# A change to a kernel

A Trainium2 kernel in raw Bass. Each change is traced through the code before it is run; then its result is given, and at the end why.

## The inputs

From the reference program:

~~~python
kernel_name = 'mk_conv_preact_d2_conv_nchw256_d2b389'
~~~

The reference program's inputs, by name, type and shape:

~~~text
x: float32 [4, 256, 128, 128]
L0_conv_w_qkv: float32 [256, 768]
L0_conv_w_out: float32 [256, 256]
L0_conv_bias_table: float32 [441, 4]
L1_conv_running_mean: float32 [256]
L1_conv_running_var: float32 [256]
L1_conv_weight: float32 [256]
L1_conv_bias: float32 [256]
L1_conv_source_rate: float32 []
~~~

## The kernel

This version passes the check below. Parts that the changes do not touch are left out, as marked.

~~~python
import concourse.bass as bass
from concourse import mybir
from contextlib import ExitStack
def conv_preact_kernel(nc, x, w_qkv, w_out, bias_table, running_mean, running_var, weight, bias,
                       source_rate, out):
    f32, f32r = mybir.dt.float32, mybir.dt.float32r
    ALU, ACT, AX = mybir.AluOpType, mybir.ActivationFunctionType, mybir.AxisListType
    NIMG, CH, H, W = x.shape
    P = 128
    KC = CH // P
    HEADS, WIN, MAXN = 4, 4, 5
    DH = CH // HEADS
    PIX = WIN * WIN
    TOK = NIMG * PIX
    HP = HEADS // 2
    STRIPS = H // WIN
    STEPS_PER_STRIP = 4
    WPS = W // WIN // STEPS_PER_STRIP
    WP = WPS // 2
    NT = WPS * TOK
    NSTEP = STRIPS * STEPS_PER_STRIP
# ... lines 22 to 28 stand in the diff
    GROUP = CH // 32
    GN_EPS, BN_EPS, CL_EPS = 1e-5, 1e-5, 1e-5
    QSCALE = float(DH) ** -0.5
    NREL = 2 * WIN - 1
    x_bk = x.rearrange("b (k p) h w -> (b k) p (h w)", p=P)
    x_strips = [x[:, k * P:(k + 1) * P, :, :].rearrange("b p (s r) w -> s p b (r w)", r=WIN)
                for k in range(KC)]
    out_strips = [out[:, k * P:(k + 1) * P, :, :].rearrange("b p (s r) w -> s p b (r w)", r=WIN)
                  for k in range(KC)]
    x1_dram = nc.dram_tensor("x1_strips", [STRIPS, P, STRIP], f32, kind="Internal").ap()
    rel_c = nc.dram_tensor("rel_c", [(2 * MAXN - 1) * NREL, PIX * HEADS], f32, kind="Internal").ap()
    rel_rc = nc.dram_tensor("rel_rc", [2 * MAXN - 1, PIX, PIX * HEADS], f32, kind="Internal").ap()
    ctx = ExitStack()
    with ctx:
        def sb(name, shape, dt=f32):
            return ctx.enter_context(nc.sbuf_tensor(name, shape, dt))
        def pb(name, shape):
            return ctx.enter_context(nc.psum_tensor(name, shape, f32))
        def sem(name):
# ... lines 48 to 55 stand in the diff
        v_sb = [v_all[:, i, :, :] for i in range(STEPS_PER_STRIP)]
# ... lines 57 to 68 stand in the diff
        ones = sb("ones", [P, P])
        stats = sb("stats", [P, BK, NCHUNK, 6])
        mv = sb("mv", [P, BK, 2])
        rmax = sb("rmax", [P, 2, WP * HEADS])
        rsum = sb("rsum", [P, 2, WP * HEADS])
        rinv = sb("rinv", [P, 2, WP * HEADS])
        gsc = sb("gsc", [P, BK])
        gsh = sb("gsh", [P, BK])
        fin_a = sb("fin_a", [P, BK])
# ... lines 78 to 85 stand in the diff
        ps_c = pb("ps_c", [P, 1024])
        w_loaded, par_loaded = sem("w_loaded"), sem("par_loaded")
        relc_done, relrc_done, bias_loaded = sem("relc_done"), sem("relrc_done"), sem("bias_loaded")
        consts_ready, pads_ready = sem("consts_ready"), sem("pads_ready")
        w_hi_ready, w_lo_ready = sem("w_hi_ready"), sem("w_lo_ready")
        pool_chain = sem("pool_chain")
        p0_loaded = [sem(f"p0_loaded{i}") for i in range(SLOTS)]
        p0_stats = sem("p0_stats")
        small = sem("small")
# ... lines 95 to 100 stand in the diff
        q_evac, k_evac, v_evac = sem("q_evac"), sem("k_evac"), sem("v_evac")
        biased, max_ready, shifted, exp_done = sem("biased"), sem("max_ready"), sem("shifted"), sem("exp_done")
        sum_ready, inv_ready, norm_done = sem("sum_ready"), sem("inv_ready"), sem("norm_done")
        pt_ready, o_evac, olo_ready, res_done = sem("pt_ready"), sem("o_evac"), sem("olo_ready"), sem("res_done")
        x1_stats, x1_stored = sem("x1_stats"), sem("x1_stored")
        p2_loaded = [sem(f"p2_loaded{i}") for i in range(SLOTS2)]
        p2_stored = [sem(f"p2_stored{i}") for i in range(SLOTS2)]
        fin_done = sem("fin_done")
        def steps(eng, body, peeled=1):
# ... lines 110 to 117 left out
            for g in range(3):
                body(STRIPS, g, lambda lag, g=g: lag > g)
        def slot(eng, i, n):
            return i % n if isinstance(i, int) else eng.snap(i & (n - 1))
        def xs_at(s, k, lo, n):
            v = xs[:, s:s + 1, :] if isinstance(s, int) else xs[:, bass.ds(s, 1), :]
            v = v.rearrange("p a f -> p (a f)")
            return v[:, k * NIMG * ROW + lo:k * NIMG * ROW + lo + n]
# ... lines 126 to 137 stand in the diff
            return r * SLOTS2 + (s - SLOTS)
        block = ctx.enter_context(nc.Block())
        @block.sync
        def _(sp):
            def piece(t, q):
                return x_bk[t:t + 1, :, q * STRIP:(q + 1) * STRIP] if isinstance(t, int) else \
                    x_bk[bass.ds(t, 1), :, q * STRIP:(q + 1) * STRIP]
            for q in range(SLOTS):
                sp.dma_start(xs[:, q, :], piece(0, q).rearrange("a p f -> p (a f)")).then_inc(p0_loaded[q], 16)
            with sp.Fori(1, BK) as t:
                read = [sp.snap(t * SLOTS + (q + 1 - SLOTS)) for q in range(SLOTS)]
                for q in range(SLOTS):
                    sp.wait_ge(p0_stats, read[q])
                    sp.dma_start(xs[:, q, :], piece(t, q).rearrange("a p f -> p (a f)")).then_inc(p0_loaded[q], 16)
            sp.dma_start(wf[:, :, 0:3 * CH], w_qkv.rearrange("(k p) n -> p k n", p=P)).then_inc(w_loaded, 16)
            sp.dma_start(wf[:, :, 3 * CH:4 * CH], w_out.rearrange("(k p) n -> p k n", p=P)).then_inc(w_loaded, 16)
            def load(i, s):
                for k in range(KC):
                    src = x_strips[k][i:i + 1] if isinstance(i, int) else x_strips[k][bass.ds(i, 1)]
                    v = xs[:, s:s + 1, :] if isinstance(s, int) else xs[:, bass.ds(s, 1), :]
                    v = v.rearrange("p a f -> p (a f)")[:, k * NIMG * ROW:(k + 1) * NIMG * ROW]
                    sp.dma_start(v.rearrange("p (b f) -> p b f", b=NIMG),
                                 src.rearrange("a p b f -> p (a b) f")).then_inc(x_loaded, 16)
            for i in range(SLOTS - 1):
                sp.wait_ge(p0_stats, (BK - 1) * SLOTS + i + 1)
                if i:
                    sp.wait_ge(x_loaded, 32 * i)
                load(i, i)
            sp.wait_ge(p0_stats, BK * SLOTS)
            sp.wait_ge(x_loaded, 32 * (SLOTS - 1))
            load(SLOTS - 1, SLOTS - 1)
            def store(m, s):
                dst = x1_dram[m:m + 1] if isinstance(m, int) else x1_dram[bass.ds(m, 1)]
                v = xs[:, s:s + 1, :] if isinstance(s, int) else xs[:, bass.ds(s, 1), :]
                sp.dma_start(dst.rearrange("a p f -> p (a f)"), v.rearrange("p a f -> p (a f)")).then_inc(x1_stored, 16)
# ... lines 173 to 179 stand in the diff
                sp.wait_ge(x1_stored, stored)
                sp.wait_ge(x_loaded, loaded)
                load(ahead, s)
            def fetch(m, s):
                for k in range(KC):
# ... lines 185 to 196 stand in the diff
                written = sp.snap(r * 32)
                for s in range(SLOTS2):
                    sp.wait_ge(p2_stored[s], written)
                    fetch(strips[s], s)
            for s in range(P2_REST):
                sp.wait_ge(p2_stored[s], 32 * (P2_FULL + 1))
                fetch(p2_strip(P2_FULL + 1, s), s)
        @block.gpsimd
        def _(pool):
            pool.memset(ident[:], 0.0).then_inc(pool_chain, 1)
            pool.memset(gmat[:], 1.0 / GROUP).then_inc(pool_chain, 1)
            pool.memset(ones[:], 1.0).then_inc(consts_ready, 1)
# ... lines 209 to 216 left out
                               pattern=[[GROUP, P // GROUP], [0, GROUP]], channel_multiplier=-1).then_inc(consts_ready, 1)
            pool.memset(kbd[:], 0.0).then_inc(pads_ready, 1)
            pool.memset(ptbd[:], 0.0).then_inc(pads_ready, 1)
            pool.wait_ge(w_hi_ready, 1)
            pool.tensor_tensor(wlo[:], wf[:], whi[:], ALU.subtract).then_inc(w_lo_ready, 1)
# ... lines 222 to 228 stand in the diff
                if ok(1):
                    pool.wait_ge(max_ready, n)
                    j = (g - 1) % 2
                    p3 = prob[j].rearrange("p w h t -> p (w h) t")
                    pool.tensor_tensor(p3, p3, rmax[:, j, :].unsqueeze(2).broadcast_to([P, WP * HEADS, TOK]),
                                       ALU.subtract).then_inc(shifted, 1)
                if ok(-1):
                    pool_i, pool_g = (i, g + 1) if g + 1 < STEPS_PER_STRIP else (i + 1, 0)
                    low_part(pool_i, pool_g, n + 1)
                if ok(1):
                    pool.wait_ge(inv_ready, n)
                    pool.tensor_tensor(p3, p3, rinv[:, j, :].unsqueeze(2).broadcast_to([P, WP * HEADS, TOK]),
                                       ALU.mult).then_inc(norm_done, 1)
            steps(pool, body)
        @block.scalar
        def _(act):
            for n, v in enumerate((running_mean, running_var, weight, bias)):
                for k in range(KC):
                    act.dma_start(prm[:, n, k:k + 1], v[k * P:(k + 1) * P].unsqueeze(1)).then_inc(par_loaded, 16)
            act.dma_start(rate[:, 0:1], source_rate.broadcast_to([P, 1])).then_inc(par_loaded, 16)
            TE, F = HEADS, PIX * HEADS
            for c1 in range(WIN):
                src = bass.AP(bias_table.tensor, (c1 + WIN - 1) * TE,
# ... lines 252 to 254 left out
            act.wait_ge(relc_done, 16 * WIN)
            for r1 in range(WIN):
                for c1 in range(WIN):
                    src = bass.AP(rel_c.tensor, (r1 + WIN - 1) * F + c1 * WIN * TE,
# ... lines 259 to 262 left out
            for half in range(2):
                for f1 in range(NIMG):
                    src = bass.AP(rel_rc.tensor, (f1 + MAXN - 1) * PIX * F, [[F, PIX], [-PIX * F, NIMG], [1, F]])
                    q0 = half * TOK + f1 * PIX
                    act.dma_start(bias_kh[q0:q0 + PIX].rearrange("p (f t) h -> p f (t h)", f=NIMG), src)\
# ... lines 268 to 290 stand in the diff
                if ok(-STEPS_PER_STRIP):
                    if g == 0:
                        act.wait_ge(x_loaded, i * 32 + 64)
                        if not isinstance(i, int) or i > 0:
                            act.wait_ge(xhi_ready, i * STEPS_PER_STRIP)
                            act.wait_ge(xlo_ready, i * STEPS_PER_STRIP)
                    nxt = i + 1 if isinstance(i, int) else act.snap(i + 1)
# ... lines 298 to 305 stand in the diff
                if ok(0):
                    act.wait_ge(q_done, n + 1)
                    act.activation(q_sb[:].rearrange("p a t -> p (a t)"), ps_a0[:], ACT.Copy, scale=QSCALE).then_inc(q_evac, 1)
                    if ok(-1):
                        if g + 1 < STEPS_PER_STRIP:
                            high_part(i, g + 1)
# ... lines 312 to 314 left out
                    for hh in range(2):
                        rows = slice(hh * DH, (hh + 1) * DH)
                        ins = act.activation(kbd[rows, :, :, hh, :].rearrange("p a w t -> p (a w) t"),
                                             ps_a1[rows, :].rearrange("p (aw t) -> p aw t", t=TOK), ACT.Copy)
                    ins.then_inc(k_evac, 1)
                if ok(1):
                    act.wait_ge(shifted, n)
                    p2 = prob[(g - 1) % 2].rearrange("p w h t -> p (w h t)")
                    act.activation(p2, p2, ACT.Exp).then_inc(exp_done, 1)
                if ok(0):
                    act.wait_ge(v_done, n + 1)
# ... lines 326 to 338 stand in the diff
                    dst = out_strips[k][m:m + 1] if isinstance(m, int) else out_strips[k][bass.ds(m, 1)]
                    act.dma_start(dst.rearrange("a p b f -> p (a b) f"),
                                  p2_bufs[s][k].rearrange("p (b f) -> p b f", b=NIMG))\
                        .then_inc(p2_stored[s], 16)
            for s in range(SLOTS2):
# ... lines 344 to 349 left out
            for s in range(SLOTS2):
                act.wait_ge(p2_stored[s], 32 * (P2_FULL + 1 + (s < P2_REST)))
        @block.tensor
        def _(pe):
            def small_mm(n, dst, lhsT, parts):
                pe.wait_ge(to_pe, n)
                for j, r in enumerate(parts):
# ... lines 357 to 365 stand in the diff
                def project_qk(ps, col0):
                    for a in range(HP):
                        cols = slice(col0 + a * P, col0 + (a + 1) * P)
                        terms = [(w[:, k, cols], t[:, k, :]) for k in range(KC) for w, t in ((whi, hi), (whi, lo), (wlo, hi))]
                        for j, (w, t) in enumerate(terms):
                            ins = pe.matmul(ps[:, a * NT:(a + 1) * NT], w, t, start=(j == 0), stop=(j == len(terms) - 1))
                    return ins
                if ok(1):
# ... lines 374 to 380 stand in the diff
                        rows = slice(w % 2 * TOK, (w % 2 + 1) * TOK)
                        for a in range(HP):
                            c = w // 2 * HEADS * TOK + a * 2 * TOK
                            ins = pe.matmul(ps_b[rows, c:c + 2 * TOK], q_sb[:, a, w * TOK:(w + 1) * TOK],
                                            kbd[:, a, w, :, :].rearrange("p h t -> p (h t)"), start=True, stop=True)
                    ins.then_inc(s_done, 1)
                if ok(0):
                    pe.wait_ge(xhi_ready, n + 1)
                    pe.wait_ge(xlo_ready, n + 1)
# ... lines 390 to 394 left out
                    project_qk(ps_a1, CH).then_inc(k_done, 1)
                if ok(0):
                    pe.wait_ge(q_evac, n + 1)
                    for w in range(WP):
                        toks = slice(w * 2 * TOK, (w + 1) * 2 * TOK)
                        terms = [(t[:, k, toks], wt[:, k, 2 * CH:3 * CH]) for k in range(KC) for t, wt in ((hi, whi), (hi, wlo), (lo, whi))]
                        for j, (t, wt) in enumerate(terms):
                            ins = pe.matmul(ps_a0[:, w * CH:(w + 1) * CH], t, wt, start=(j == 0), stop=(j == len(terms) - 1))
                    ins.then_inc(v_done, 1)
                if ok(3):
                    pe.wait_ge(olo_ready, n - 2)
# ... lines 406 to 418 stand in the diff
                    for w in range(WP):
                        for a in range(HP):
                            for hh in range(2):
                                h = 2 * a + hh
                                ins = pe.matmul(ps_c[hh * DH:(hh + 1) * DH, a * NT + w * P:a * NT + (w + 1) * P],
                                                v_sb[(g - 2) % 4][:, w, h * DH:(h + 1) * DH],
# ... lines 425 to 433 stand in the diff
            def link(ins):
# ... lines 435 to 472 stand in the diff
                    dst = stats[:, t:t + 1, c, :] if isinstance(t, int) else stats[:, bass.ds(t, 1), c, :]
                    ins = dve.bn_stats(dst.rearrange("p a s -> p (a s)"), xs[:, q, j * 512:(j + 1) * 512])
                ins.then_inc(p0_stats, 1)
            with dve.Fori(0, BK - 1) as t:
                for q in range(SLOTS):
                    dve.wait_ge(p0_loaded[q], t * 16 + 16)
                    piece_stats(t, q)
            dve.wait_ge(p0_stats, (BK - 1) * SLOTS)
            aggregate(range(BK - 1))
            for q in range(SLOTS):
                dve.wait_ge(p0_loaded[q], BK * 16)
                piece_stats(BK - 1, q)
            dve.wait_ge(p0_stats, BK * SLOTS)
# ... lines 486 to 504 stand in the diff
            dve.wait_ge(par_loaded, 16 * (1 + 4 * KC))
# ... lines 506 to 511 stand in the diff
                    k, b = divmod(piece, NIMG)
                    dst = stats[:, b * KC + k, m:m + 1, :] if isinstance(m, int) else stats[:, b * KC + k, bass.ds(m, 1), :]
                    ins = dve.bn_stats(dst.rearrange("p a s -> p (a s)"), xs_at(s, k, b * ROW, ROW))
                if piece == BK - 1:
                    ins.then_inc(x1_stats, 16)
            def transpose_probs(pr):
                B = TOK // 2
                for v in range(2):
                    for qh in range(2):
                        for kh in range(2):
                            ins = dve.transpose(
                                ptbd[v * TOK + kh * B:v * TOK + (kh + 1) * B, :, :, :, v, qh * B:(qh + 1) * B]
                                .rearrange("p w a h t -> p (w a h) t"),
                                pr[v * TOK + qh * B:v * TOK + (qh + 1) * B, :, :, kh * B:(kh + 1) * B]
                                .rearrange("p w h t -> p (w h) t"))
                return ins
            dve.wait_ge(pads_ready, 2)
            def body(i, g, ok):
                n = i * STEPS_PER_STRIP + g
                j = (g - 1) % 2
# ... lines 532 to 538 stand in the diff
                    TT(prob[j].rearrange("p w h t -> p w (h t)"), ps_b[:].rearrange("p (w f) -> p w f", w=WP),
                       bias_sb[:].rearrange("p h t -> p (h t)").unsqueeze(1).broadcast_to([P, WP, HEADS * TOK]),
                       ALU.add).then_inc(biased, 1)
                    dve.wait_ge(biased, n)
                    dve.tensor_reduce(rmax[:, j, :], p3, AX.X, ALU.max).then_inc(max_ready, 1)
                if ok(2):
                    dve.wait_ge(norm_done, n - 1)
                    if ok(3):
                        dve.wait_ge(pv_done, n - 2)
                    transpose_probs(prob[g % 2]).then_inc(pt_ready, 1)
                if ok(1):
                    dve.wait_ge(exp_done, n)
# ... lines 551 to 602 stand in the diff
            def masked_min(dst, mask, values):
                link(TT(sq(t(21, 16)), sq(mask), over_j(values), ALU.mult))
                link(dve.tensor_reduce(dst, sq(t(21, 16)), AX.X, ALU.min))
            masked_min(nn, cand, idx)
            nbr, adj = t(22, 16), t(23, 16)
            link(TT(sq(nbr), over_i(nn), over_j(idx), ALU.is_equal))
            link(TT(nbr, nbr, eye, ALU.add))
            c3 = cube[:, 0, :].rearrange("p (i j m) -> p i j m", j=NIMG, m=NIMG)
            link(TT(c3, sq(nbr).unsqueeze(2).broadcast_to([P, NIMG, NIMG, NIMG]),
# ... lines 612 to 664 stand in the diff
                        v, j = p2_bufs[s][k][:, b * ROW:(b + 1) * ROW], k * NIMG + b
                        ins = TS(v, v, fin_a[:, j:j + 1], fin_d[:, j:j + 1], ALU.mult, ALU.add)
                ins.then_inc(fin_done, 1)
            for s in range(SLOTS2):
                if s >= SLOTS:
                    dve.wait_ge(p2_loaded[s], 32)
                finish(s)
            with dve.Fori(1, P2_FULL + 1) as r:
                for s in range(SLOTS2):
                    dve.wait_ge(p2_loaded[s], r * 32 if s < SLOTS else r * 32 + 32)
                    finish(s)
# ... lines 676 to 682 stand in the diff
def kernel(**inputs):
    import numpy as _np
    import concourse.bacc as _bacc
    from concourse import mybir as _mybir
# ... lines 687 to 699 left out
~~~

## The check

Each version is built for the chip and then run in the instruction-level simulator with its race detector on. The run must end, and the outputs must be finite and agree with the reference within bounds. A version can fail by a data race, a semaphore race, a deadlock, NaN or inf, wrong values, a read of memory that it has not written, or a refusal by the build. The simulator fills memory that was never written with NaN and refuses most reads of bytes that still belong to an earlier tile.

## Change 1, to the kernel above

~~~diff
--- before.py
+++ after.py
@@ -22,7 +22,7 @@
     ROW = WIN * W
     STRIP = KC * NIMG * ROW
     SLOTS = 4
-    SLOTS2 = SLOTS + 5
+    SLOTS2 = SLOTS + 8
     BK = NIMG * KC
     HW = H * W
     NCHUNK = HW // 512
@@ -48,8 +48,6 @@
             return ctx.enter_context(nc.semaphore(name))
         xs = sb("xs", [P, SLOTS, STRIP])
         xn = sb("xn", [P, 2, STRIP])
-        xhi = [sb(f"xhi{i}", [P, KC, NT], f32r) for i in range(2)]
-        xlo = [sb(f"xlo{i}", [P, KC, NT], f32r) for i in range(2)]
         q_sb = sb("q_sb", [P, HP, NT])
         kbd = sb("kbd", [P, HP, WPS, 2, TOK])
         v_all = sb("v_all", [P, STEPS_PER_STRIP, WP, CH])
@@ -57,12 +55,9 @@
         prob_all = sb("prob_all", [P, 2, WP, HEADS, TOK])
         prob = [prob_all[:, i, :, :, :] for i in range(2)]
         ptbd = sb("ptbd", [P, WP, HP, 2, 2, TOK])
-        ot_hi = sb("ot_hi", [P, HP, NT], f32r)
-        ot_lo = sb("ot_lo", [P, HP, NT], f32r)
+        spare = sb("spare", [P, STRIP // KC])
         wf = sb("wf", [P, KC, 4 * CH])
-        whi = sb("whi", [P, KC, 4 * CH], f32r)
-        wlo = sb("wlo", [P, KC, 4 * CH], f32r)
-        bias_kh = sb("bias_kh", [P, TOK, HEADS])
+        bias_kh = spare[:, 0:TOK * HEADS].rearrange("p (t h) -> p t h", h=HEADS)
         bias_sb = sb("bias_sb", [P, HEADS, TOK])
         ident = sb("ident", [P, P])
         gmat = sb("gmat", [P, P])
@@ -78,8 +73,20 @@
         fin_d = sb("fin_d", [P, BK])
         prm = sb("prm", [P, 4, KC])
         rate = sb("rate", [P, 2])
-        sc = sb("sc", [P, 40, 16])
+        sc = sb("sc", [P, 35, 16])
         cube = sb("cube", [P, 2, 64])
+        with ExitStack() as pass1:
+            def sb1(name, shape):
+                return pass1.enter_context(nc.sbuf_tensor(name, shape, f32r))
+            xhi_all = sb1("xhi_all", [P, 2, KC, NT])
+            xlo_all = sb1("xlo_all", [P, 2, KC, NT])
+            ot_all = sb1("ot_all", [P, 2, HP, NT])
+            whi = sb1("whi", [P, KC, 4 * CH])
+            wlo = sb1("wlo", [P, KC, 4 * CH])
+        xhi = [xhi_all[:, i, :, :] for i in range(2)]
+        xlo = [xlo_all[:, i, :, :] for i in range(2)]
+        ot_hi, ot_lo = ot_all[:, 0, :, :], ot_all[:, 1, :, :]
+        late = sb("late", [P, 5, STRIP // KC])
         ps_a0 = pb("ps_a0", [P, 1024])
         ps_a1 = pb("ps_a1", [P, 1024])
         ps_b = pb("ps_b", [P, 1024])
@@ -95,6 +102,7 @@
         to_pe, from_pe = sem("to_pe"), sem("from_pe")
         to_act, from_act = sem("to_act"), sem("from_act")
         x_loaded = sem("x_loaded")
+        xn0_ready = sem("xn0_ready")
         xn_ready, xhi_ready, xlo_ready = sem("xn_ready"), sem("xhi_ready"), sem("xlo_ready")
         q_done, k_done, v_done = sem("q_done"), sem("k_done"), sem("v_done")
         s_done, pv_done, out_done = sem("s_done"), sem("pv_done"), sem("out_done")
@@ -126,12 +134,22 @@
         def xn_at(s):
             v = xn[:, s:s + 1, :] if isinstance(s, int) else xn[:, bass.ds(s, 1), :]
             return v.rearrange("p a f -> p (a f)").rearrange("p (k f) -> p k f", k=KC)
+        def normalise_aps(eng, i, k, b, w0, w1):
+            src = xs_at(slot(eng, i, SLOTS), k, b * ROW, ROW).rearrange("p (r w c) -> p w r c", r=WIN, c=WIN)
+            dst = xn_at(slot(eng, i, 2))[:, k, :].rearrange("p (w b r c) -> p b w r c", b=NIMG, r=WIN, c=WIN)[:, b]
+            j = b * KC + k
+            return dst[:, w0:w1], src[:, w0:w1], gsc[:, j:j + 1], gsh[:, j:j + 1]
+        FIRST_PARTS = [(0, WPS), (WPS, STEPS_PER_STRIP * WPS)]
         HALF = STRIP // KC
         p2_bufs = [[xs[:, s, k * HALF:(k + 1) * HALF] for k in range(KC)] for s in range(SLOTS)]
+        p2_bufs += [[wf[:].rearrange("p k n -> p (k n)"), spare[:]]]
         p2_bufs += [[xn[:, s, k * HALF:(k + 1) * HALF] for k in range(KC)] for s in range(2)]
-        p2_bufs += [[v_all[:, 2 * k:2 * k + 2, :, :].rearrange("p i w c -> p (i w c)") for k in range(KC)],
+        p2_bufs += [[late[:, 0, :], late[:, 1, :]],
+                    [v_all[:, 2 * k:2 * k + 2, :, :].rearrange("p i w c -> p (i w c)") for k in range(KC)],
                     [kbd[:].rearrange("p a w h t -> p (a w h t)"), ptbd[:].rearrange("p w a h v t -> p (w a h v t)")],
-                    [prob_all[:].rearrange("p i w h t -> p (i w h t)"), wf[:].rearrange("p k n -> p (k n)")]]
+                    [prob_all[:].rearrange("p i w h t -> p (i w h t)"), late[:, 2, :]],
+                    [late[:, 3, :], late[:, 4, :]]]
+        assert len(p2_bufs) == SLOTS2
         P2_FIRST = [STRIPS - SLOTS + s for s in range(SLOTS)] + list(range(SLOTS2 - SLOTS))
         P2_FULL, P2_REST = divmod(STRIPS - SLOTS2, SLOTS2)
         def p2_strip(r, s):
@@ -173,7 +191,7 @@
             with sp.Fori(1, STRIPS - SLOTS + 1) as i:
                 s = slot(sp, i + (SLOTS - 1), SLOTS)
                 before, ahead = sp.snap(i - 1), sp.snap(i + (SLOTS - 1))
-                steps_before, stored, loaded = sp.snap(i * STEPS_PER_STRIP), sp.snap(i * 16), sp.snap(i * 32 + 32 * (SLOTS - 1))
+                steps_before, stored, loaded = sp.snap(i * (KC * STEPS_PER_STRIP)), sp.snap(i * 16), sp.snap(i * 32 + 32 * (SLOTS - 1))
                 sp.wait_ge(res_done, steps_before)
                 store(before, s)
                 sp.wait_ge(x1_stats, stored)
@@ -185,12 +203,15 @@
                     src = x1_dram[m:m + 1] if isinstance(m, int) else x1_dram[bass.ds(m, 1)]
                     src = src.rearrange("a p f -> p (a f)")[:, k * HALF:(k + 1) * HALF]
                     sp.dma_start(p2_bufs[s][k], src).then_inc(p2_loaded[s], 16)
-            sp.wait_ge(xlo_ready, NSTEP)
-            sp.wait_ge(xhi_ready, NSTEP)
+            free = {SLOTS: [(w_lo_ready, 1)],
+                    SLOTS + 1: [(xlo_ready, NSTEP), (xhi_ready, NSTEP)],
+                    SLOTS + 3: [(v_done, NSTEP)],
+                    SLOTS + 4: [(pv_done, NSTEP)],
+                    SLOTS + 6: [(out_done, KC * NSTEP)]}
             sp.wait_ge(x1_stored, 16 * (STRIPS - SLOTS))
             for s in range(SLOTS, SLOTS2):
-                if s == SLOTS + 2:
-                    sp.wait_ge(pv_done, NSTEP)
+                for signal, count in free.get(s, []):
+                    sp.wait_ge(signal, count)
                 fetch(P2_FIRST[s], s)
             with sp.Fori(1, P2_FULL + 1) as r:
                 strips = [sp.snap(p2_strip(r, s)) for s in range(SLOTS2)]
@@ -222,7 +243,7 @@
             def low_part(i, g, m):
                 src = xn_at(slot(pool, i, 2))[:, :, g * NT:(g + 1) * NT]
                 pool.wait_ge(xhi_ready, m + 1)
-                pool.tensor_tensor(xlo[g % 2][:], src, xhi[g % 2][:], ALU.subtract).then_inc(xlo_ready, 1)
+                pool.tensor_tensor(xlo[g % 2], src, xhi[g % 2], ALU.subtract).then_inc(xlo_ready, 1)
             low_part(0, 0, 0)
             def body(i, g, ok):
                 n = i * STEPS_PER_STRIP + g
@@ -268,23 +289,26 @@
                         .then_inc(bias_loaded, 16)
             act.wait_ge(w_loaded, 32)
             act.activation(whi[:], wf[:], ACT.Copy).then_inc(w_hi_ready, 1)
-            act.wait_ge(to_act, 1)
-            act.activation(sc[:, 1, 0:BK], sc[:, 0, 0:BK], ACT.Sqrt).then_inc(from_act, 1)
+            def root(n, src):
+                act.wait_ge(to_act, n)
+                act.activation(sc[:, 1, 0:src.shape[-1]], src, ACT.Sqrt).then_inc(from_act, 1)
+            root(1, sc[:, 0, 0:BK])
             def normalise(i, piece):
                 k, b = divmod(piece, NIMG)
-                src = xs_at(slot(act, i, SLOTS), k, b * ROW, ROW).rearrange("p (r w c) -> p w r c", r=WIN, c=WIN)
-                dst = xn_at(slot(act, i, 2))[:, k, :].rearrange("p (w b r c) -> p b w r c", b=NIMG, r=WIN, c=WIN)[:, b]
-                j = b * KC + k
-                act.activation(dst, src, ACT.Identity, bias=gsh[:, j:j + 1], scale=gsc[:, j:j + 1]).then_inc(xn_ready, 1)
+                dst, src, scale, shift = normalise_aps(act, i, k, b, 0, STEPS_PER_STRIP * WPS)
+                act.activation(dst, src, ACT.Identity, bias=shift, scale=scale).then_inc(xn_ready, 1)
+            def high_part(i, g):
+                src = xn_at(slot(act, i, 2))[:, :, g * NT:(g + 1) * NT]
+                act.activation(xhi[g % 2], src, ACT.Copy).then_inc(xhi_ready, 1)
             act.wait_ge(small, SMALL_GN0)
             act.wait_ge(x_loaded, 32)
-            for piece in range(BK):
-                normalise(0, piece)
-            def high_part(i, g):
-                src = xn_at(slot(act, i, 2))[:, :, g * NT:(g + 1) * NT]
-                act.activation(xhi[g % 2][:], src, ACT.Copy).then_inc(xhi_ready, 1)
-            act.wait_ge(xn_ready, BK)
-            high_part(0, 0)
+            for part, (w0, w1) in enumerate(FIRST_PARTS):
+                for b in range(NIMG):
+                    dst, src, scale, shift = normalise_aps(act, 0, 0, b, w0, w1)
+                    act.activation(dst, src, ACT.Identity, bias=shift, scale=scale).then_inc(xn0_ready, 1)
+                if part == 0:
+                    act.wait_ge(xn0_ready, BK)
+                    high_part(0, 0)
             act.wait_ge(pads_ready, 2)
             def body(i, g, ok):
                 n = i * STEPS_PER_STRIP + g
@@ -298,8 +322,10 @@
                     normalise(nxt, 2 * g)
                     normalise(nxt, 2 * g + 1)
                 if ok(-1):
+                    if isinstance(i, int) and n == 0:
+                        act.wait_ge(xn0_ready, 2 * BK)
                     if g == STEPS_PER_STRIP - 1:
-                        act.wait_ge(xn_ready, i * BK + 2 * BK)
+                        act.wait_ge(xn_ready, i * BK + BK)
                     if ok(1):
                         act.wait_ge(v_done, n)
                         act.wait_ge(xlo_ready, n)
@@ -326,13 +352,11 @@
                     act.activation(v_sb[g].rearrange("p w c -> p (w c)"), ps_a0[:], ACT.Copy).then_inc(v_evac, 1)
                 if ok(2):
                     act.wait_ge(pv_done, n - 1)
-                    act.activation(ot_hi[:].rearrange("p a t -> p (a t)"), ps_c[:], ACT.Copy).then_inc(o_evac, 1)
+                    act.activation(ot_hi.rearrange("p a t -> p (a t)"), ps_c[:], ACT.Copy).then_inc(o_evac, 1)
             steps(act, body)
-            for r in range(2):
-                act.wait_ge(to_act, 2 + r)
-                act.activation(sc[:, 1, 0:BK], sc[:, 0, 0:BK], ACT.Sqrt).then_inc(from_act, 1)
-            act.wait_ge(to_act, 4)
-            act.activation(sc[:, 1, 0:BK], sc[:, 0, 0:BK], ACT.Sqrt).then_inc(from_act, 1)
+            root(2, sc[:, 0, 0:BK])
+            root(3, ps_b[:, 0:NIMG * NIMG:NIMG + 1])
+            root(4, sc[:, 0, 0:BK])
             def store(m, s, count):
                 act.wait_ge(fin_done, count)
                 for k in range(KC):
@@ -357,9 +381,12 @@
                     ins = pe.matmul(dst, lhsT, r, start=(j == 0), stop=(j == len(parts) - 1))
                 ins.then_inc(from_pe, 1)
             pe.wait_ge(consts_ready, 3)
+            def group_mms(n):
+                small_mm(n, ps_b[:, 0:BK], gmat[:], [mv[:, :, 0]])
+                small_mm(n + 1, ps_b[:, 0:BK], gmat[:], [mv[:, :, 1], sc[:, 3, 0:BK]])
+            group_mms(1)
+            pe.wait_ge(w_hi_ready, 1)
             pe.wait_ge(w_lo_ready, 1)
-            small_mm(1, ps_b[:, 0:BK], gmat[:], [sc[:, 2, 0:BK]])
-            small_mm(2, ps_b[:, 0:BK], gmat[:], [sc[:, 3, 0:BK]])
             def body(i, g, ok):
                 n = i * STEPS_PER_STRIP + g
                 hi, lo = xhi[g % 2], xlo[g % 2]
@@ -374,7 +401,7 @@
                     pe.wait_ge(q_evac, n)
                     pe.wait_ge(k_evac, n)
                     if ok(4):
-                        pe.wait_ge(res_done, n - 3)
+                        pe.wait_ge(res_done, (n - 3) * KC)
                     elif ok(2):
                         pe.wait_ge(biased, n - 1)
                     for w in range(WPS):
@@ -406,13 +433,13 @@
                     if ok(1):
                         pe.wait_ge(biased, n)
                     else:
-                        pe.wait_ge(res_done, n - 3)
+                        pe.wait_ge(res_done, (n - 3) * KC)
                     for m in range(KC):
                         terms = [(w[:, k, 3 * CH + m * P:3 * CH + (m + 1) * P], t[:, k, :]) for k in range(KC)
                                  for w, t in ((whi, ot_hi), (whi, ot_lo), (wlo, ot_hi))]
                         for j, (w, t) in enumerate(terms):
                             ins = pe.matmul(ps_b[:, m * NT:(m + 1) * NT], w, t, start=(j == 0), stop=(j == len(terms) - 1))
-                    ins.then_inc(out_done, 1)
+                        ins.then_inc(out_done, 1)
                 if ok(2):
                     pe.wait_ge(pt_ready, n - 1)
                     pe.wait_ge(v_evac, n - 1)
@@ -425,9 +452,8 @@
                                                 ptbd[:, w, a, hh, :, :].rearrange("p v t -> p (v t)"), start=True, stop=True)
                     ins.then_inc(pv_done, 1)
             steps(pe, body)
-            small_mm(3, ps_b[:, 0:BK], gmat[:], [sc[:, 2, 0:BK]])
-            small_mm(4, ps_b[:, 0:BK], gmat[:], [sc[:, 3, 0:BK]])
-            small_mm(5, ps_b[:, 0:16], ones[:], [sc[:, 10, 0:16], sc[:, 11, 0:16]])
+            group_mms(3)
+            small_mm(5, ps_b[:, 0:NIMG * NIMG], ones[:], [cube[:, 0, k * 16:(k + 1) * 16] for k in range(KC)])
         @block.vector
         def _(dve):
             chain = [0]
@@ -435,38 +461,45 @@
                 chain[0] += 1
                 ins.then_inc(small, 1)
                 dve.wait_ge(small, chain[0])
+            def aside(ins):
+                chain[0] += 1
+                ins.then_inc(small, 1)
             asks = {"pe": 0, "act": 0}
-            def ask(who):
+            def asked(who):
                 asks[who] += 1
-                there, back = (to_pe, from_pe) if who == "pe" else (to_act, from_act)
-                dve.sem_inc(there, 1)
-                dve.wait_ge(back, asks[who])
+                dve.sem_inc(to_pe if who == "pe" else to_act, 1)
+            def answered(who):
+                dve.wait_ge(from_pe if who == "pe" else from_act, asks[who])
             TT, TS, STT = dve.tensor_tensor, dve.tensor_scalar, dve.scalar_tensor_tensor
-            def rsqrt(dst, v, n):
-                ask("act")
-                y, t = sc[:, 1, 0:n], sc[:, 4, 0:n]
-                link(dve.reciprocal(y, sc[:, 1, 0:n]))
+            def rsqrt_asked(v):
+                asked("act")
+                aside(TS(sc[:, 9, 0:v.shape[-1]], v, -0.5, None, ALU.mult))
+            def rsqrt(dst):
+                n = dst.shape[-1]
+                y, minus_half_v, t = sc[:, 1, 0:n], sc[:, 9, 0:n], sc[:, 4, 0:n]
+                answered("act")
+                link(dve.reciprocal(y, y))
                 link(TT(t, y, y, ALU.mult))
-                link(TT(t, t, v, ALU.mult))
-                link(TS(t, t, -0.5, 1.5, ALU.mult, ALU.add))
-                link(TT(dst, y, t, ALU.mult))
+                link(TT(t, t, minus_half_v, ALU.mult))
+                link(STT(out=dst, in0=t, scalar=1.5, in1=y, op0=ALU.add, op1=ALU.mult))
             def aggregate(rows):
                 for j in rows:
                     ins = dve.bn_aggr(mv[:, j, :], stats[:, j, :, :].rearrange("p n s -> p (n s)"))
                 return ins
+            off = sc[:, 2, 0:BK]
             def group_norm():
-                mean, var = mv[:, :, 0], mv[:, :, 1]
-                link(dve.tensor_copy(sc[:, 2, 0:BK], mean))
-                ask("pe")
-                gm, t = sc[:, 5, 0:BK], sc[:, 6, 0:BK]
-                link(dve.tensor_copy(gm, ps_b[:, 0:BK]))
-                link(TT(t, sc[:, 2, 0:BK], gm, ALU.subtract))
-                link(TT(t, t, t, ALU.mult))
-                link(TT(sc[:, 3, 0:BK], t, var, ALU.add))
-                ask("pe")
+                asked("pe")
+                answered("pe")
+                gm = sc[:, 5, 0:BK]
+                aside(dve.tensor_copy(gm, ps_b[:, 0:BK]))
+                link(TT(off, mv[:, :, 0], ps_b[:, 0:BK], ALU.subtract))
+                link(TT(sc[:, 3, 0:BK], off, off, ALU.mult))
+                asked("pe")
+                answered("pe")
                 link(TS(sc[:, 0, 0:BK], ps_b[:, 0:BK], GN_EPS, None, ALU.add))
-                rsqrt(gsc[:], sc[:, 0, 0:BK], BK)
-                link(STT(out=gsh[:], in0=gm, scalar=-1.0, in1=gsc[:], op0=ALU.mult, op1=ALU.mult))
+                rsqrt_asked(sc[:, 0, 0:BK])
+                rsqrt(gsc[:])
+                aside(STT(out=gsh[:], in0=gm, scalar=-1.0, in1=gsc[:], op0=ALU.mult, op1=ALU.mult))
             def piece_stats(t, q):
                 for j in range(STRIP // 512):
                     c = q * (STRIP // 512) + j
@@ -486,19 +519,27 @@
             link(aggregate([BK - 1]))
             group_norm()
             assert chain[0] == SMALL_GN0, chain[0]
+            dve.wait_ge(small, SMALL_GN0)
+            dve.wait_ge(x_loaded, 32)
+            for w0, w1 in FIRST_PARTS:
+                for b in range(NIMG):
+                    dst, src, scale, shift = normalise_aps(dve, 0, 1, b, w0, w1)
+                    TS(dst, src, scale, shift, ALU.mult, ALU.add).then_inc(xn0_ready, 1)
             dve.wait_ge(bias_loaded, 16 * 8)
-            link(dve.tensor_copy(bias_sb[:], bias_kh[:].rearrange("p t h -> p h t")))
+            link(dve.tensor_copy(bias_sb[:], bias_kh.rearrange("p t h -> p h t")))
             def t(n, w=BK):
                 return sc[:, n, 0:w]
             def kb(ap):
                 return ap.rearrange("p (b k) -> p k b", k=KC)
+            def k3(ap):
+                return ap.rearrange("p (k b) -> p k b", k=KC)
             def sq(ap):
                 return ap.rearrange("p (i j) -> p i j", j=NIMG)
             def over_i(ap):
                 return ap.unsqueeze(2).broadcast_to([P, NIMG, NIMG])
             def over_j(ap):
                 return ap.unsqueeze(1).broadcast_to([P, NIMG, NIMG])
-            idx, eye, mixed = t(14, NIMG), t(15, 16), t(35, 4)
+            idx, eye, mixed, far = t(14, NIMG), t(15, 16), t(24, 4), t(12, 16)
             for b in range(NIMG):
                 link(dve.memset(sc[:, 14, b:b + 1], float(b - NIMG)))
             link(TT(sq(eye), over_i(idx), over_j(idx), ALU.is_equal))
@@ -506,6 +547,8 @@
             link(TS(rate[:, 0:1], rate[:, 0:1], 0.0, 1.0, ALU.max, ALU.min))
             link(TS(rate[:, 1:2], rate[:, 0:1], -1.0, 1.0, ALU.mult, ALU.add))
             link(TS(mixed, prm[:, 0:2, :].rearrange("p a k -> p (a k)"), rate[:, 0:1], None, ALU.mult))
+            link(TS(mixed[:, KC:2 * KC], mixed[:, KC:2 * KC], BN_EPS, None, ALU.add))
+            link(TS(far, eye, 1e30, 1.0, ALU.mult, ALU.add))
             def strip_stats(m, pieces):
                 s = slot(dve, m, SLOTS)
                 for piece in pieces:
@@ -532,7 +575,7 @@
                 p3 = prob[j].rearrange("p w h t -> p (w h) t")
                 if ok(3):
                     dve.wait_ge(o_evac, n - 2)
-                    TT(ot_lo[:].rearrange("p a t -> p (a t)"), ps_c[:], ot_hi[:].rearrange("p a t -> p (a t)"),
+                    TT(ot_lo.rearrange("p a t -> p (a t)"), ps_c[:], ot_hi.rearrange("p a t -> p (a t)"),
                        ALU.subtract).then_inc(olo_ready, 1)
                 if ok(1):
                     dve.wait_ge(s_done, n)
@@ -551,52 +594,52 @@
                     dve.tensor_reduce(rsum[:, j, :], p3, AX.X, ALU.add).then_inc(sum_ready, 1)
                     dve.wait_ge(sum_ready, n)
                     dve.reciprocal(rinv[:, j, :], rsum[:, j, :]).then_inc(inv_ready, 1)
+                last = isinstance(i, int) and i == STRIPS and g == 2
                 if ok(3):
-                    dve.wait_ge(out_done, n - 2)
                     sg = (g - 3) % 4
                     si = i if g == 3 else (i - 1 if isinstance(i, int) else dve.snap(i - 1))
                     s = slot(dve, si, SLOTS)
                     for m in range(KC):
+                        dve.wait_ge(out_done, n * KC - (3 * KC - m - 1))
                         v = xs_at(s, m, 0, NIMG * ROW).rearrange("p (br w) -> p br w", w=W)
                         v = v[:, :, sg * WPS * WIN:(sg + 1) * WPS * WIN].rearrange("p br (j c) -> p br j c", c=WIN)
                         o = ps_b[:, m * NT:(m + 1) * NT].rearrange("p (j br c) -> p br j c", br=NIMG * WIN, c=WIN)
                         ins = TT(v, o, v, ALU.add)
-                    ins.then_inc(res_done, 1)
+                        ins.then_inc(res_done, 1)
+                        if last:
+                            dve.wait_ge(res_done, (NSTEP - 1) * KC + m + 1)
+                            strip_stats(STRIPS - 1, range(m * NIMG, (m + 1) * NIMG))
                 m = (i - 1 if g >= 2 else i - 2) if isinstance(i, int) else dve.snap(i - 1 if g >= 2 else i - 2)
-                if not isinstance(m, int) or m >= 0:
+                if not last and (not isinstance(m, int) or m >= 0):
                     if g == 2:
-                        dve.wait_ge(res_done, i * STEPS_PER_STRIP)
+                        dve.wait_ge(res_done, i * (KC * STEPS_PER_STRIP))
                     p = (g - 2) % STEPS_PER_STRIP
-                    if isinstance(i, int) and i == STRIPS and g == 2:
-                        strip_stats(m, range(BK))
-                    else:
-                        strip_stats(m, (2 * p, 2 * p + 1))
+                    strip_stats(m, (2 * p, 2 * p + 1))
             steps(dve, body, peeled=2)
             dve.wait_ge(x1_stats, 16 * STRIPS)
             link(aggregate(range(BK)))
             group_norm()
             mu, sg2 = t(7), t(8)
-            link(TT(mu, mv[:, :, 0], sc[:, 5, 0:BK], ALU.subtract))
-            link(TT(mu, mu, gsc[:], ALU.mult))
-            link(TT(sg2, mv[:, :, 1], gsc[:], ALU.mult))
-            link(TT(sg2, sg2, gsc[:], ALU.mult))
-            link(TS(sg2, sg2, float(HW) / (HW - 1), None, ALU.mult))
-            for k in range(KC):
-                m_k = kb(mu)[:, k, :]
-                link(TT(t(10 + k, 16).rearrange("p (i j) -> p i j", j=NIMG), m_k.unsqueeze(2).broadcast_to([P, NIMG, NIMG]),
-                        m_k.unsqueeze(1).broadcast_to([P, NIMG, NIMG]), ALU.mult))
-            ask("pe")
-            gram = t(12, 16)
-            link(dve.tensor_copy(gram, ps_b[:, 0:16]))
-            link(dve.memset(sc[:, 0, 0:BK], 1.0))
-            link(dve.tensor_copy(sc[:, 0, 0:NIMG], gram[:, 0:16:NIMG + 1]))
-            rn = t(13, BK)
-            rsqrt(rn, sc[:, 0, 0:BK], BK)
+            KII = [P, KC, NIMG, NIMG]
+            link(TT(mu, off, gsc[:], ALU.mult))
+            g4 = cube[:, 0, 0:KC * NIMG * NIMG].rearrange("p (k i j) -> p k i j", k=KC, i=NIMG)
+            link(TT(g4, kb(mu).unsqueeze(3).broadcast_to(KII), kb(mu).unsqueeze(2).broadcast_to(KII), ALU.mult))
+            asked("pe")
+            gw = t(11)
+            wt = prm[:, 2, :].unsqueeze(2).broadcast_to([P, KC, NIMG])
+            aside(TS(sg2, mv[:, :, 1], float(HW) / (HW - 1), None, ALU.mult))
+            aside(TT(k3(gw), kb(gsc[:]), wt, ALU.mult))
+            link(TT(t(10), gsc[:], gsc[:], ALU.mult))
+            link(TT(sg2, sg2, t(10), ALU.mult))
+            answered("pe")
+            gram = ps_b[:, 0:16]
+            rn = t(13, NIMG)
+            rsqrt_asked(gram[:, 0:16:NIMG + 1])
+            rsqrt(rn)
             dist = t(16, 16)
-            link(TT(sq(dist), sq(gram), over_i(rn[:, 0:NIMG]), ALU.mult))
-            link(TT(sq(dist), sq(dist), over_j(rn[:, 0:NIMG]), ALU.mult))
-            link(TS(dist, dist, -1.0, 1.0, ALU.mult, ALU.add))
-            link(STT(out=dist, in0=eye, scalar=1e30, in1=dist, op0=ALU.mult, op1=ALU.add))
+            link(TT(sq(dist), sq(gram), over_i(rn), ALU.mult))
+            link(TT(sq(dist), sq(dist), over_j(rn), ALU.mult))
+            link(STT(out=dist, in0=dist, scalar=-1.0, in1=far, op0=ALU.mult, op1=ALU.add))
             dmin, cand, nn = t(17, NIMG), t(18, 16), t(19, NIMG)
             link(dve.tensor_reduce(dmin, sq(dist), AX.X, ALU.min))
             link(TT(sq(cand), sq(dist), over_i(dmin), ALU.is_equal))
@@ -612,53 +655,40 @@
                     sq(nbr).unsqueeze(1).broadcast_to([P, NIMG, NIMG, NIMG]), ALU.mult))
             link(dve.tensor_reduce(sq(adj), c3, AX.X, ALU.add))
             link(TS(adj, adj, 0.0, None, ALU.is_gt))
-            link(STT(out=t(24, 16), in0=eye, scalar=-1.0, in1=adj, op0=ALU.mult, op1=ALU.add))
-            link(TS(adj, t(24, 16), 0.0, None, ALU.is_gt))
-            lab, near = t(25, NIMG), t(26, NIMG)
-            link(dve.tensor_copy(lab, idx))
-            for _ in range(NIMG - 1):
-                masked_min(near, adj, lab)
-                link(TT(lab, lab, near, ALU.min))
-            oh, ohT, den = t(27, 16), t(28, 16), t(29, NIMG)
-            link(TT(sq(oh), over_i(lab), over_j(idx), ALU.is_equal))
-            link(dve.tensor_copy(sq(ohT), oh.rearrange("p (i l) -> p l i", l=NIMG)))
-            link(dve.tensor_reduce(den, sq(ohT), AX.X, ALU.add))
-            link(TS(den, den, CL_EPS, None, ALU.add))
-            rden = t(39, NIMG)
-            link(dve.reciprocal(rden, den))
-            KLI = [P, KC, NIMG, NIMG]
-            c4 = [cube[:, c, 0:32].rearrange("p (k l i) -> p k l i", k=KC, l=NIMG) for c in range(2)]
-            def k3(ap):
-                return ap.rearrange("p (k l) -> p k l", k=KC)
-            def weighted(dst, vals):
-                link(TT(c4[1], sq(ohT).unsqueeze(1).broadcast_to(KLI), vals, ALU.mult))
+            lab = [idx] + [t(25 + r, NIMG) for r in range(NIMG - 1)]
+            for r in range(NIMG - 1):
+                masked_min(lab[r + 1], adj, lab[r])
+            part, size = t(28, 16), t(29, NIMG)
+            link(TT(sq(part), over_i(lab[-1]), over_j(lab[-1]), ALU.is_equal))
+            link(dve.tensor_reduce(size, sq(part), AX.X, ALU.add))
+            link(TS(size, size, CL_EPS, None, ALU.add))
+            link(dve.reciprocal(size, size))
+            link(TT(sq(part), sq(part), over_i(size), ALU.mult))
+            c4 = [cube[:, c, 0:32].rearrange("p (k b i) -> p k b i", k=KC, b=NIMG) for c in range(2)]
+            def over_cluster(dst, vals):
+                link(TT(c4[1], sq(part).unsqueeze(1).broadcast_to(KII), vals, ALU.mult))
                 link(dve.tensor_reduce(k3(dst), c4[1], AX.X, ALU.add))
-                link(TT(k3(dst), k3(dst), rden.unsqueeze(1).broadcast_to([P, KC, NIMG]), ALU.mult))
-            cm, cs, cd = t(30), t(31), t(32)
-            weighted(cm, kb(mu).unsqueeze(2).broadcast_to(KLI))
-            weighted(cs, kb(sg2).unsqueeze(2).broadcast_to(KLI))
-            link(TT(c4[0], kb(mu).unsqueeze(2).broadcast_to(KLI), k3(cm).unsqueeze(3).broadcast_to(KLI), ALU.subtract))
+            mug, sgg, v2 = t(33), t(34), sc[:, 0, 0:BK]
+            over_cluster(mug, kb(mu).unsqueeze(2).broadcast_to(KII))
+            link(TT(c4[0], kb(mu).unsqueeze(2).broadcast_to(KII), k3(mug).unsqueeze(3).broadcast_to(KII), ALU.subtract))
             link(TT(c4[0], c4[0], c4[0], ALU.mult))
-            weighted(cd, c4[0])
-            link(TT(cs, cs, cd, ALU.add))
-            def of_image(dst, per_cluster):
-                link(TT(c4[1], sq(oh).unsqueeze(1).broadcast_to(KLI), k3(per_cluster).unsqueeze(2).broadcast_to(KLI), ALU.mult))
-                link(dve.tensor_reduce(k3(dst), c4[1], AX.X, ALU.add))
-            mug, sgg = t(33), t(34)
-            of_image(mug, cm)
-            of_image(sgg, cs)
-            for n, v in enumerate((mug, sgg)):
-                link(STT(out=k3(v), in0=k3(v), scalar=rate[:, 1:2], in1=mixed[:, n * KC:(n + 1) * KC].unsqueeze(2).broadcast_to([P, KC, NIMG]),
-                         op0=ALU.mult, op1=ALU.add))
-            link(TS(sc[:, 0, 0:BK], sgg, BN_EPS, None, ALU.add))
-            rw = t(36)
-            rsqrt(rw, sc[:, 0, 0:BK], BK)
-            link(TT(k3(rw), k3(rw), prm[:, 2, :].unsqueeze(2).broadcast_to([P, KC, NIMG]), ALU.mult))
-            link(TT(k3(t(37)), k3(rw), kb(gsc[:]), ALU.mult))
-            link(TS(fin_a[:], t(37), 1.0, None, ALU.add))
-            link(TT(k3(t(38)), kb(gsh[:]), k3(mug), ALU.subtract))
-            link(TT(t(38), t(38), rw, ALU.mult))
-            link(TT(k3(fin_d[:]), k3(t(38)), prm[:, 3, :].unsqueeze(2).broadcast_to([P, KC, NIMG]), ALU.add))
+            link(TT(c4[0], c4[0], kb(sg2).unsqueeze(2).broadcast_to(KII), ALU.add))
+            over_cluster(sgg, c4[0])
+            def blend(dst, v, n):
+                return STT(out=k3(dst), in0=k3(v), scalar=rate[:, 1:2],
+                           in1=mixed[:, n * KC:(n + 1) * KC].unsqueeze(2).broadcast_to([P, KC, NIMG]),
+                           op0=ALU.mult, op1=ALU.add)
+            link(blend(v2, sgg, 1))
+            rsqrt_asked(v2)
+            m_all, gm_w, rw = t(31), t(6), t(30)
+            link(blend(m_all, mug, 0))
+            link(TT(k3(gm_w), kb(gsh[:]), k3(m_all), ALU.subtract))
+            link(TT(k3(gm_w), k3(gm_w), wt, ALU.mult))
+            rsqrt(rw)
+            aside(TT(gw, gw, rw, ALU.mult))
+            link(TT(gm_w, gm_w, rw, ALU.mult))
+            aside(TS(fin_a[:], gw, 1.0, None, ALU.add))
+            link(TT(k3(fin_d[:]), k3(gm_w), prm[:, 3, :].unsqueeze(2).broadcast_to([P, KC, NIMG]), ALU.add))
             def finish(s):
                 for k in range(KC):
                     for b in range(NIMG):
@@ -676,7 +706,7 @@
             for s in range(P2_REST):
                 dve.wait_ge(p2_loaded[s], 32 * (P2_FULL + 1 + (s >= SLOTS)))
                 finish(s)
-SMALL_GN0 = 13
+SMALL_GN0 = 11
 _INS = ["x", "L0_conv_w_qkv", "L0_conv_w_out", "L0_conv_bias_table", "L1_conv_running_mean",
         "L1_conv_running_var", "L1_conv_weight", "L1_conv_bias", "L1_conv_source_rate"]
 _OUT = ((4, 256, 128, 128), "float32")
~~~

### Trace

1. Hunks in order.
- `SLOTS2` 9 to 12.
- Separate `xhi/xlo/ot_hi/ot_lo/whi/wlo` and `bias_kh` removed; `spare` and a `bias_kh` view of it added.
- `sc` 40 to 35 rows; f32r tensors moved to an inner stack `pass1`, `late` allocated after it closes.
- New semaphore `xn0_ready`; `normalise_aps`, `FIRST_PARTS`, new `p2_bufs`.
- sync: `res_done` counts times KC; `free` table of waits.
- gpsimd: views without `[:]`.
- scalar: `root`; first strip normalised in parts, k=0 only.
- tensor: `out_done` per m, `group_mms` reads `mv`, gram operands in `cube`.
- vector: `aside`, split asks, k=1 of strip 0 normalised, per-m residual, shorter final arithmetic, `SMALL_GN0` 11.

2. Space, in bytes per partition. ROW=512, STRIP=4096, NT=512. xs 65536, xn 32768, q_sb 4096, kbd 8192, v_all 16384, prob_all 8192, ptbd 8192, spare 8192, wf 8192: 159744. bias_sb 1024, ident/gmat/ones 1536, stats 6144, mv 64, rmax/rsum/rinv 384, four BK vectors 128, prm 32, rate 8, sc 2240, cube 512: 171816. Both `pass1` and `late` take 40960: 212776. The Trainium skill's SBUF page gives about 208 KiB, 212992. It fits narrowly, and padding `rate` to 32 bytes costs only 24.

3. Overlay. `late[0..4]` are 8192 bytes each and lie on xhi_all, xlo_all, ot_all, whi, wlo. `p2_bufs` is 4+1+2+1+1+1+1+1=12, as asserted. Who still reads each at fetch?
- Slot 4: wf, last read by `tensor_tensor(wlo...)`, closed by `(w_lo_ready, 1)`. Its `spare` half was read by the bias copy, which is linked before any `res_done`, and `x1_stored` depends on that.
- Slots 5, 6: xn, closed by the `xlo_ready`/`xhi_ready` waits.
- Slot 7: xhi/xlo, last read by the V matmul, `(v_done, NSTEP)`; q and k matmuls stand earlier, and matmuls complete in program order.
- Slots 8, 9: v_all, kbd, ptbd, by `(pv_done, NSTEP)`.
- Slots 10, 11: prob_all, ot, whi, wlo, by `(out_done, KC * NSTEP)` = 256, which the last `ok(3)` step reaches.

4. Pass 2 counts. `divmod(20, 12)` = (1, 8). First: strips 28..31 and 0..7; r=1: 8..19; rest s=0..7: 20..27. Strips 0..27 were stored. Rest waits: s<4 `p2_loaded` 64 (loads at r=1 and rest), s>=4 96 (three loads). `p2_stored` 64 before the rest fetches. All agree.

5. Residual counts. `n * KC - (3 * KC - m - 1)` at n=3 is 1 for m=0 and 2 for m=1; at n=130, 255 and 256. Each m is a whole 2 KiB bank of ps_b, so the vector read of bank m=0 does not meet the matmul into m=1. PE reuse waits `(n - 3) * KC`: all halves of completed steps. At i, g=2 the vector wait is 8i, meaning steps to 4i-1, equal to what was just issued. The last strip waits 254+m+1 before `strip_stats` of image half m. Closed.

6. `SMALL_GN0`: aggregate 1, gm copy 2, off 3, square 4, eps 5, -0.5v 6, reciprocal 7, y*y 8, product 9, STT 10, gsh 11. It matches. PE reading `mv` is preceded by `link(aggregate([BK - 1]))`, with earlier rows issued before it on the strict FIFO vector queue.

7. First strip. Vector runs
`TS(dst, src, scale, shift, ALU.mult, ALU.add).then_inc(xn0_ready, 1)`
four times for windows 0..7, then four times for 8..31, with no wait between the two parts. Scalar runs four `activation(...).then_inc(xn0_ready, 1)` for windows 0..7, then
`act.wait_ge(xn0_ready, BK)` with BK=8, then `high_part(0, 0)`.
Which eight increments can meet the wait? Intended: four scalar plus four vector of part 0. Is vector part 1 held until the scalar wait has passed? The printed loop `for w0, w1 in FIRST_PARTS` holds nothing on scalar. So one scalar and seven vector increments also make 8.

8. Does the scalar engine's own order rescue it? Scalar contributes at most 4 before the wait, so at least 4 come from vector and its part 0 is complete. The other side is not covered: the scalar activations may be in flight when the sequencer passes the wait. The Trainium skill on VectorE measures same-engine read-after-write without a semaphore as stale, with a ScalarE accumulator output used as the next scale also stale. `high_part(0, 0)` reads `xn[:, 0]` windows 0..7, written by those activations, and the removed code held it by `act.wait_ge(xn_ready, BK)`, where only scalar incremented. Here one semaphore takes increments from two unordered engines, and value 8 does not name a set of them. This is a semaphore race on the code's structure, whatever the timing.

9. The second wait, `act.wait_ge(xn0_ready, 2 * BK)` at n=0, asks 16, the full total of 8+8. Only one set meets it, so it closes. The gpsimd low part for step 0 relies on `xhi_ready`, hence inherits step 7's ambiguity.

10. Gram root. `rsqrt_asked(gram[:, 0:16:NIMG + 1])` does `sem_inc` to scalar and then `TS(...)` on the same ps_b columns, while `root(3, ps_b[:, 0:NIMG * NIMG:NIMG + 1])` reads them on scalar. Nothing orders the two reads. The Trainium skill's PSUM page counts ScalarE read with VectorE read of one bank and quadrant as a collision. This is a possible second fault, but it stands after all 128 steps.

11. Arithmetic. `-0.5*v*y*y + 1.5` times y is the old Newton step. `part` with equal labels divided by size replaces the one-hot pair; the variance uses the mean of sg2 plus squared deviation over the cluster, the same sum. BN_EPS moved into `mixed[:, KC:]` is added once. The gram accumulates two `cube` slices of 16, as before. No wrong value is seen.

12. Weighing. The overlay, counts and space close. The ambiguous 8 on `xn0_ready` stands before the main loop and exists on every schedule; the ps_b read pair comes far later and depends on read pairs being flagged. The forecast is a semaphore race first, with a data race report as the nearest alternative.

Verdict before the run: it fails with a semaphore race (chance of passing: 12 in 100).

### Result

The version failed with a semaphore race.

~~~text
SemaphoreRace: Activation (I-445) waits for semaphore $121 xn0_ready >= 8, which can be met by Activation (I-440) (incremented it to 1), DVE (I-2516) (incremented it to 2), Activation (I-441) (incremented it to 3), DVE (I-2517) (incremented it to 4), Activation (I-442) (incremented it to 5), DVE (I-2518) (incremented it to 6), Activation (I-443) (incremented it to 7), DVE (I-2519) (incremented it to 8) and also by DVE (I-2516) (incremented it to 2), DVE (I-2517) (incremented it to 4), DVE (I-2518) (incremented it to 6), DVE (I-2519) (incremented it to 8), DVE (I-2520) (incremented it to 9), DVE (I-2521) (incremented it to 10), DVE (I-2522) (incremented it to 11), DVE (I-2523) (incremented it to 12): on hardware the wait may pass after either.
~~~

## Trying a fix

Steps 7 and 8 found this. Activation I-445 waits for `xn0_ready` >= 8; four Activation and four DVE increments meet it, and so do DVE I-2516 to I-2523 alone. Each engine needs its own semaphore, including at the later `2 * BK` wait.

~~~diff
--- before.py
+++ after.py
@@ -103,5 +103,5 @@
         to_act, from_act = sem("to_act"), sem("from_act")
         x_loaded = sem("x_loaded")
-        xn0_ready = sem("xn0_ready")
+        xn0_ready, xn0_k1_ready = sem("xn0_ready"), sem("xn0_k1_ready")
         xn_ready, xhi_ready, xlo_ready = sem("xn_ready"), sem("xhi_ready"), sem("xlo_ready")
         q_done, k_done, v_done = sem("q_done"), sem("k_done"), sem("v_done")
@@ -308,5 +308,6 @@
                     act.activation(dst, src, ACT.Identity, bias=shift, scale=scale).then_inc(xn0_ready, 1)
                 if part == 0:
-                    act.wait_ge(xn0_ready, BK)
+                    act.wait_ge(xn0_ready, NIMG)
+                    act.wait_ge(xn0_k1_ready, NIMG)
                     high_part(0, 0)
             act.wait_ge(pads_ready, 2)
@@ -324,5 +325,6 @@
                 if ok(-1):
                     if isinstance(i, int) and n == 0:
-                        act.wait_ge(xn0_ready, 2 * BK)
+                        act.wait_ge(xn0_ready, 2 * NIMG)
+                        act.wait_ge(xn0_k1_ready, 2 * NIMG)
                     if g == STEPS_PER_STRIP - 1:
                         act.wait_ge(xn_ready, i * BK + BK)
@@ -525,5 +527,5 @@
                 for b in range(NIMG):
                     dst, src, scale, shift = normalise_aps(dve, 0, 1, b, w0, w1)
-                    TS(dst, src, scale, shift, ALU.mult, ALU.add).then_inc(xn0_ready, 1)
+                    TS(dst, src, scale, shift, ALU.mult, ALU.add).then_inc(xn0_k1_ready, 1)
             dve.wait_ge(bias_loaded, 16 * 8)
             link(dve.tensor_copy(bias_sb[:], bias_kh.rearrange("p t h -> p h t")))
~~~

Each semaphore now has one incrementing engine, so 4 means its part 0 and 8 both parts. The four vector increments of part 1 follow the counted ones in that engine's order. No tile grows and no wait is circular. The remaining risk is a fault hidden until now: the unordered scalar and vector reads of `ps_b` from step 10, or the larger pass 2 overlay. Both read as likely to pass the check. Chance of passing: 80 in 100.

The patched version failed with a data race.

~~~text
PsumBankConflict: PSUM bank conflict (core 0): DVE READ(ps_b) and the earlier Activation READ(ps_b) both use PSUM bank 4, partitions 0-31, and nothing orders them: the earlier instruction is Activation instruction #1193 and engine DVE is only synchronized with Activation instructions through #1192. Two engines may not access one 2048-byte PSUM bank within the same 32-partition quadrant at the same time, reads included and whether or not their bytes overlap (here partitions 0-127 on Activation and 0-127 on DVE): the bank is one single-ported RAM per partition and the hardware does not arbitrate. On trn2 the NEFF runs to completion and NRT reports TRAINIUM_NC_ERROR_TYPE_PSUM_COLLISION (NRT_EXEC_COMPLETED_WITH_ERR, code 1004), a colliding read can return corrupted data and a colliding Activation or DVE write is mostly dropped; measured for every pairing of a PE write, an Activation read or write and a DVE read or write in one block, clean across quadrants and across banks. Order the two with a semaphore wait, or put them on different banks. (neuron-cc's scheduler fences such pairs, in a
~~~

### A second try, on top of the first

The first try's fault is gone, and the second fault that step 10 suspected now shows. The message, cut at its end, says that a DVE read of `ps_b` is ordered after Activation only through #1192, while Activation #1193 reads the same bank 4. In `rsqrt_asked(gram[:, 0:16:NIMG + 1])` the vector engine raises `to_act` and then runs its `TS` on `ps_b`; `root(3, ps_b[:, 0:NIMG * NIMG:NIMG + 1])` reads that bank meanwhile. The `from_act` wait stands only in `rsqrt`. Change 1 set this off by passing PSUM instead of the `sc` copy. One repair is to finish the vector read before the ask. Only this call needs it: the other `rsqrt_asked` calls and `root` calls take `sc`, where shared reads are harmless.

~~~diff
--- before.py
+++ after.py
@@ -637,5 +637,6 @@
             gram = ps_b[:, 0:16]
             rn = t(13, NIMG)
-            rsqrt_asked(gram[:, 0:16:NIMG + 1])
+            link(TS(sc[:, 9, 0:NIMG], gram[:, 0:16:NIMG + 1], -0.5, None, ALU.mult))
+            asked("act")
             rsqrt(rn)
             dist = t(16, 16)
~~~

`link` waits for the vector read to complete before `to_act` rises, and `answered("act")` inside `rsqrt` holds the later `dist` read of `ps_b` until the scalar root is done, so both orders close. `link` adds one to `chain` exactly as `aside` did, and `SMALL_GN0` is counted earlier. Values are unchanged. What remains is a fault in the final arithmetic or pass 2, where the traced counts agree. Chance of passing: 90 in 100.

The patched version passed the check.

The last run confirms that `xn0_k1_ready` and the linked `TS` before `asked("act")` pass together; it was not run on a chip. Both faults are cured. The vector `-0.5` product no longer overlaps the scalar root. Placing it after `answered("act")` would order the reads too. The first try's "Both read as likely to pass the check" was false for the step 10 reads: the next run stopped on them.

## Why change 1 failed

The first message gives the rule: a wait must not be meetable by different increments. An uncounted increment that can replace a missing counted one is safe only when ordered after the wait or after the counted increments; vector's second part had neither order relative to scalar's activations. Before the change `act.wait_ge(xn_ready, BK)` counted scalar increments alone.

A chip is exposed too. `high_part(0, 0)` reads `xn` written by the four activations just before it. The Trainium skill on VectorE reports stale same-engine reads without a semaphore, including a ScalarE accumulator output used as the next scale. Damage needs vector to get ahead of scalar and was not run.

The second fault's rule is in its message and on the PSUM page: two engines need an order on one bank and quadrant, reads included. Before the change `link(dve.tensor_copy(gram, ps_b[:, 0:16]))` finished vector's only read of the gram in PSUM, and the root read `sc`.

The trace in hindsight. Steps 7 and 8 decided the verdict, and they hold. Step 5 has a wrong word: `strip_stats(STRIPS - 1, range(m * NIMG, (m + 1) * NIMG))` takes `k` = m for all four images, so it covers channel half m and not an "image half". Step 7's example of one scalar and seven vector increments is valid; the message shows the extreme, eight vector and none from scalar.

Recounts hold: 212776 bytes against about 208 KiB, `SMALL_GN0` 11, `out_done` 255 and 256 at n=130, pass 2 rest waits 64 and 96.

Step 10 was right as well: the second run stopped on its pair of reads, so the check does flag read pairs, which step 12 had left open. The patched version keeps the space, the overlay and the counts, so its result supports the trace's finding that they close.

To carry over. When work on one buffer is split between two engines that count on one semaphore, check for each partial wait whether one engine's later increments can replace the other's missing ones. A wait for the full total does not have this fault; a partial one whose missing increments can be replaced so can be cured by a semaphore per engine, or by the later increments ordered after the wait or after the counted ones. When an SBUF copy of a PSUM result is dropped, check that its readers on different engines are ordered, reads included.
